# A change to a kernel

A Trainium2 kernel in raw Bass. Each change is traced through the code before it is run; then its result is given, and at the end why.

## The inputs

From the reference program:

~~~python
kernel_name = 'mk_flamingo_gated_d1_seqx_r2_4541a5'
~~~

The reference program's inputs, by name, type and shape:

~~~text
x: float32 [32, 224, 512]
ctx_768: float32 [32, 750, 384]
mask_BxS_bk0: bool [32, 224]
g_xattn: float32 [1]
g_ffn: float32 [1]
L0_xattn_Wq: float32 [512, 512]
L0_xattn_Wkv: float32 [1024, 384]
L0_ffn_w1: float32 [2048, 512]
L0_ffn_b1: float32 [2048]
L0_ffn_w2: float32 [512, 2048]
L0_ffn_b2: float32 [512]
~~~

## The kernel

This version passes the check below. Parts that the changes do not touch are left out, as marked.

~~~python
from contextlib import ExitStack
import concourse.bass as bass
from concourse import mybir
F32, F32R = mybir.dt.float32, mybir.dt.float32r
BF16, F16 = mybir.dt.bfloat16, mybir.dt.float16
I32, U8 = mybir.dt.int32, mybir.dt.uint8
ALU = mybir.AluOpType
ACT = mybir.ActivationFunctionType
AX = mybir.AxisListType
LN_EPS = 1e-5
RMS_EPS = 1e-5
CLIP = 1e-5
LEVELS = 127.0
ROUND = 12582912.0
HALF_BIAS = 1536.0
ROUND_HALF = ROUND + 0x6600
def gated_cross_attention_bit_ffn(nc, x, ctx_t, mask_row, mask_col, g_xattn, g_ffn,
                                  wq_t, wkv_t, w1_t, b1, w2_t, b2, out):
    B, S, D = x.shape
    C, M = ctx_t.shape[1], ctx_t.shape[2]
    F = w1_t.shape[1]
    H = 16
    HD = D // H
    SCALE = HD ** -0.5
    DC, CC, FC = D // 128, C // 128, F // 128
    NBLK = 4
    R = S // NBLK
    HPG = 128 // HD
    NG = H // HPG
    NP = H // 2
    PW = 2 * HD
    RP = 2 * R
    MJ = 6
    MC = M // MJ
    MH = MJ // 2
    BANK = 512
    SEGS = ((0, BANK), (BANK, M))
    QTR = 8
    NQ = B // QTR
    ROWS = B * S
    NT = ROWS // 128
    NX = 4
    FS = F // BANK
    WP = F
# ... lines 45 to 48 left out
    with outer:
        def sem(name):
            return outer.enter_context(nc.semaphore(name))
        def allocator(stack):
            return lambda name, shape, dt=F32: stack.enter_context(nc.sbuf_tensor(name, shape, dt))
        attn_d = nc.dram_tensor("attn_rows", [ROWS, D], F32, kind="Internal").ap()
        vmean_d = nc.dram_tensor("vmean_rows", [B, D], F32, kind="Internal").ap()
        x_flat = x.rearrange("b s d -> (b s) d")
        out_flat = out.rearrange("b s d -> (b s) d")
        psum = outer.enter_context(nc.psum_tensor("psum", [128, 8, BANK], F32))
# ... lines 59 to 64 left out
        w_raw = sb("w_raw", [128, 2 * DC * F])
        stage = w_raw[:, 0:DC * F]
        w_sums = sb("w_sums", [128, 2 * DC])
        w_sum = sb("w_sum", [128, 2])
        w_mean = sb("w_mean", [128, 2])
        w_scale = sb("w_scale", [128, 2])
        w_scales = sb("w_scales", [128, 2, DC])
# ... lines 72 to 122 left out
        a_wq, a_wkv, a_w1 = sem("a_wq"), sem("a_wkv"), sem("a_w1")
# ... lines 124 to 130 left out
        a_w2, a_wsum = sem("a_w2"), sem("a_wsum")
        a_wmm, a_wmean, a_wround = sem("a_wmm"), sem("a_wmean"), sem("a_wround")
# ... lines 133 to 136 left out
        class Path:
            def __init__(self, slot, blocks):
                self.sems = []
                def new(name):
                    self.sems.append(sem(f"p{slot}_{name}"))
                    return self.sems[-1]
# ... lines 143 to 158 left out
        for p in (last, rest):
            primed += p.sems
        def wait(eng, s, value):
            if any(s is t for t in primed):
                value = value + 1
            if not isinstance(value, int) or value > 0:
                eng.wait_ge(s, value)
        class Chain:
            def __init__(self, eng, name):
                self.eng, self.sem, self.n = eng, own[name], 0
            def step(self, ins):
                self.n += 1
                ins.then_inc(self.sem, 1)
                self.eng.wait_ge(self.sem, self.n)
            def end(self):
                self.eng.sem_clear(self.sem)
                self.n = 0
        class Kinds:
            def __init__(self, eng):
                self.eng, self.next = eng, eng.alloc_register("next_kind_" + eng.engine.name)
                wait(eng, a_flag, 4)
                eng.load(self.next, kind[0:1, 0:1])
            def read_ahead(self, b):
                self.eng.load(self.next, kind[0:1, bass.ds(b + 1, 1)])
            def advance(self):
                self.kind = self.eng.snap(self.next)
        def skip(eng, counts):
            for s, n, before in counts:
                wait(eng, s, before)
                eng.sem_inc(s, n)
        def batch_paths(eng, name, b, kinds, shared, first, before_rest, on_rest, after_rest, no_rest, last_block, on_none):
            def counts(p):
                return [(s, n * p.blocks, n * p.blocks * b) for s, n in p.counts[name]]
# ... lines 192 to 202 left out
            with eng.Else():
                kinds.read_ahead(b)
                skip(eng, shared + counts(last) + counts(rest))
                on_none()
        def nothing():
            pass
        def wait_alone(eng, *waits):
            for s, v in waits:
                wait(eng, s, v)
            eng.sem_inc(met[eng.engine.name], 1)
        def rows(t, b, k, n=1):
            return t[bass.ds(b * S + k * R, n * R), :]
        def one_row(t):
            return t.rearrange("(a n) -> a n", a=1)
        with nc.Block() as block:
            @block.sync
            def _(sp):
                def load_y(b):
                    sp.dma_start(y[:], ctx_t[bass.ds(b, 1)].rearrange("a (c p) m -> p (a c) m", p=128)).then_inc(a_y, 16)
                def load_x(p, b, k):
                    sp.dma_start(xa[:, p.slot, :], rows(x_flat, b, k)).then_inc(p.x, 16)
                def store(p, b, n, k):
                    wait(sp, p.on, n + 1)
                    sp.dma_start(rows(attn_d, b, k), attn[:, p.slot, :]).then_inc(p.st, 16)
# ... lines 227 to 242 left out
                def batch(b, more):
                    kinds.advance()
                    if more:
                        wait(sp, a_yl, CC * (b + 1))
                        load_y(b + 1)
                        wait_alone(sp, (last.x, 16 * (b + 1)))
                        wait_alone(sp, (last.xt, b + 1))
                        load_x(last, b + 1, NBLK - 1)
                    def on_rest(n, k):
                        wait_alone(sp, (rest.xt, n))
                        load_x(rest, b, k)
                        store(rest, b, n, k)
                    batch_paths(sp, "sp", b, kinds, [], lambda: kinds.read_ahead(b), nothing, on_rest, nothing, nothing,
                                lambda: store(last, b, b, NBLK - 1), nothing)
# ... lines 257 to 283 left out
            def _(pool):
                ch = Chain(pool, "pool")
                for s in primed:
                    pool.sem_inc(s, 1)
                pool.memset(half[:], -0.5).then_inc(a_const, 1)
                pool.memset(ones[:], 1.0).then_inc(a_const, 1)
                ch.step(pool.memset(ident[:], 0.0))
                ch.step(pool.affine_select(out=ident[:], in_=ident[:], compare_op=ALU.not_equal, fill=1.0, base=0,
                                           pattern=[[-1, 128]], channel_multiplier=1))
                pool.tensor_copy(ident_h[:], ident[:]).then_inc(a_const, 1)
                ch.end()
                def split_y(b):
                    for c in range(CC):
                        wait(pool, a_yh, CC * b + c + 1)
                        pool.tensor_tensor(y_l[:, c, :], y[:, c, :], y_h[:, c, :].bitcast(F32), ALU.subtract).then_inc(a_yl, 1)
                def rstd(p, n):
                    wait_alone(pool, (p.mv, n + 1))
                    ch.step(pool.tensor_scalar(x_var[:], x_mv[:, 1:2], 1.0, LN_EPS, ALU.mult, ALU.add))
                    pool.tensor_tensor(x_rstd[:], x_var[:], half[0:R, :], ALU.pow).then_inc(p.rstd, 1)
                    ch.end()
                def batch(b, more):
                    kinds.advance()
                    def next_y():
                        if more:
                            wait(pool, a_v, MJ * (b + 1))
                            split_y(b + 1)
                    def first():
                        kinds.read_ahead(b)
                        rstd(last, b)
                    def on_rest(n, k):
                        rstd(rest, n)
                    batch_paths(pool, "pool", b, kinds, [], first, nothing, on_rest, nothing, nothing, next_y, next_y)
                wait(pool, a_const, 3)
                split_y(0)
                kinds = Kinds(pool)
                with pool.Fori(0, NQ - 1) as q:
                    with pool.Fori(0, QTR) as t:
                        batch(pool.snap(q * QTR + t), True)
                with pool.Fori((NQ - 1) * QTR, B - 1) as b:
                    batch(b, True)
                batch(B - 1, False)
            @block.scalar
            def _(act):
                def split_y(b, c, at):
                    act.activation(y_h[:, c, :], y[:, c, :], ACT.Copy, accum_out=y_sum[:, c, at]).then_inc(a_yh, 1)
# ... lines 329 to 339 left out
                def turned(p, n):
                    wait(act, p.xt, n + 1)
                    act.activation(xn_t[:], ps_xt, ACT.Copy).then_inc(p.xe, 1)
                def heads(p, n):
                    wait(act, p.q, n + 1)
                    for i in range(HPG):
                        r = slice(HD * i, HD * i + HD)
                        act.activation(q_h[r, p.slot, :, i, :], ps_q[r], ACT.Copy, scale=SCALE).then_inc(p.qh, 1)
# ... lines 348 to 359 left out
                def k_hi(b, g):
                    wait(act, a_k, NG * b + g + 1)
                    act.activation(k_h[:, g, :], ps_score[g % 2], ACT.Copy).then_inc(a_kh, 1)
                def batch(b, more):
                    kinds.advance()
                    def next_y(c):
                        if more:
                            if c == 0:
                                wait(act, a_y, 16 * (b + 2))
                                wait(act, a_v, MJ * (b + 1))
                            split_y(b + 1, c, bass.ds(b + 1, 1))
                    def first():
                        for g in range(2, NG):
                            k_hi(b, g)
                        turned(last, b)
                        def evac_v(j):
                            wait(act, a_v, MJ * b + j + 1)
                            act.activation(v[:, j, :], ps_v[0], ACT.Copy).then_inc(a_va, 1)
                        evac_v(0)
                        kinds.read_ahead(b)
                        heads(last, b)
                        evac_v(2)
                        evac_v(4)
                    def on_rest(n, k):
                        turned(rest, n)
                        heads(rest, n)
                        wait(act, last.rows, b)
                        wait(act, rest.rows, n)
                        attend(rest, n, range(NP + 2), lambda i: None)
                    def last_block():
                        def between(i):
                            if more and i in range(2, 2 + 2 * CC, 2):
                                next_y(i // 2 - 1)
                            if more and i == NP + 1:
                                k_hi(b + 1, 0)
                        wait(act, last.rows, b)
                        attend(last, b, range(NP + 2), between)
                        if more:
                            k_hi(b + 1, 1)
                    def on_none():
                        if more:
                            for c in range(CC):
                                next_y(c)
                            for g in range(2):
                                k_hi(b + 1, g)
                    batch_paths(act, "act", b, kinds, [(a_kh, NG - 2, NG * b + 2), (a_va, MH, MH * b)], first, nothing, on_rest,
                                lambda: wait_alone(act, (rest.rows, rest.blocks * (b + 1))), nothing, last_block, on_none)
                def mean_v(q):
                    wait(act, a_vm, q + 1)
                    wait(act, a_vmd, q * 16)
                    act.activation(vmean[:], ps_vm, ACT.Copy, scale=1.0 / M).then_inc(a_vme, 1)
# ... lines 411 to 422 left out
            def _(dve):
# ... lines 424 to 442 left out
                def layer_norm(p, n, col):
                    x_rows = xa[:, p.slot, :]
                    ch.step(dve.bn_stats(x_stats[:], x_rows))
                    dve.bn_aggr(x_mv[:], x_stats[:]).then_inc(p.mv, 1)
                    wait(dve, p.rstd, n + 1)
                    ch.step(dve.tensor_tensor(x_keep[:], x_rstd[:], mcol[:, bass.ds(col, 1)], ALU.mult))
                    dve.tensor_scalar(x_rows, x_rows, x_mv[:, 0:1], x_keep[:], ALU.subtract, ALU.mult).then_inc(p.xn, 1)
                    ch.end()
                def heads(p, n):
                    for i in range(HPG):
                        r = slice(HD * i, HD * i + HD)
                        wait(dve, p.qh, HPG * n + i + 1)
                        dve.scalar_tensor_tensor(out=q_l[r, p.slot, :, i, :], in0=ps_q[r], scalar=SCALE,
                                                 in1=q_h[r, p.slot, :, i, :].bitcast(F32),
                                                 op0=ALU.mult, op1=ALU.subtract).then_inc(p.ql, 1)
                def negated_max(p, n, i):
                    wait(dve, p.s, n * NP + (i + 1))
                    dve.tensor_reduce(nmax[:, i:i + 1], ps_score[i % 2][0:RP, :], AX.X, ALU.max,
                                      negate=True).then_inc(p.max, 1)
                def attend(p, n, between):
                    n0 = dve.snap(n * NP)
# ... lines 464 to 477 left out
                    dve.tensor_tensor(attn[:, p.slot, :].rearrange("p (m e d) -> p m e d", m=NP, e=2),
                                      ps_rows.rearrange("p (m e d) -> p m e d", m=NP, e=2),
                                      rden[:].rearrange("p (e m a) -> p m e a", e=2, a=1).to_broadcast([R, NP, 2, HD]),
                                      ALU.mult).then_inc(p.on, 1)
                    ch.end()
                def k_lo(b, g):
                    wait(dve, a_kh, NG * b + g + 1)
                    dve.tensor_tensor(k_l[:, g, :], ps_score[g % 2], k_h[:, g, :].bitcast(F32), ALU.subtract).then_inc(a_kl, 1)
                for g in range(2):
                    k_lo(0, g)
                kinds = Kinds(dve)
                def batch(b, more):
                    kinds.advance()
                    def evac_v(j):
                        wait(dve, a_v, MJ * b + j + 1)
                        dve.tensor_copy(v[:, j, :], ps_v[1]).then_inc(a_vd, 1)
                    def first():
                        wait(dve, last.x, 16 * (b + 1))
                        layer_norm(last, b, b * NBLK + NBLK - 1)
                        for g in range(2, NG):
                            k_lo(b, g)
                        heads(last, b)
                        kinds.read_ahead(b)
                        evac_v(1)
                        evac_v(3)
                    def on_rest(n, k):
                        wait(dve, rest.x, 16 * (n + 1))
                        layer_norm(rest, n, b * NBLK + k)
                        heads(rest, n)
                        for i in range(2):
                            negated_max(rest, n, i)
                        attend(rest, n, lambda i: None)
                    def start_last():
                        for i in range(2):
                            negated_max(last, b, i)
                    def no_rest():
                        start_last()
                        evac_v(MJ - 1)
                    def last_block():
                        attend(last, b, lambda i: k_lo(b + 1, 0) if more and i == NP + 1 else None)
                        if more:
                            k_lo(b + 1, 1)
                    def on_none():
                        if more:
                            for g in range(2):
                                k_lo(b + 1, g)
                    batch_paths(dve, "dve", b, kinds, [(a_kl, NG - 2, NG * b + 2), (a_vd, MH, MH * b)], first,
                                lambda: evac_v(MJ - 1), on_rest,
                                start_last, no_rest, last_block, on_none)
                def sum_y(q):
                    wait(dve, a_yh, CC * QTR * (q + 1))
                    wait(dve, a_vm, q)
                    dve.tensor_copy(y_sum8[:], y_sum[:, :, bass.ds(q * QTR, QTR)]).then_inc(a_ys, 1)
                def sum_w(t):
                    wait(dve, a_w1, 16)
                    wait(dve, a_w2, 16)
                    dve.tensor_reduce(w_sums[:, bass.ds(t, 1)], w_raw[:, bass.ds(t * WP, WP)], AX.X, ALU.add,
                                      apply_absolute_value=True).then_inc(a_wsum, 1)
                def mean_w():
                    wait(dve, a_wsum, 2 * DC)
                    dve.tensor_reduce(w_sum[:], w_sums[:].rearrange("p (i c) -> p i c", i=2), AX.X, ALU.add).then_inc(a_wsum, 1)
                    wait(dve, a_wmm, 1)
                    dve.tensor_scalar(w_mean[:], ps_w, 1.0 / (F * D), CLIP, ALU.mult, ALU.max).then_inc(a_wmean, 1)
                    wait(dve, a_wmean, 1)
                    dve.reciprocal(w_scale[:], w_mean[:]).then_inc(a_wmean, 1)
                    wait(dve, a_wmean, 2)
                    for i in range(2):
                        dve.tensor_copy(w_scales[:, i, :], w_scale[:, i:i + 1].to_broadcast([128, DC])).then_inc(a_wmean, 1)
                with dve.Fori(0, NQ - 1) as q:
                    with dve.Fori(0, QTR) as t:
                        batch(dve.snap(q * QTR + t), True)
                        with dve.If(q < 1):
                            sum_w(t)
                        with dve.Else():
                            part = w_raw[:, bass.ds(t * WP, WP)]
                            with dve.If(q < 2):
                                wait(dve, a_wmean, 4)
                                dve.tensor_scalar(part, part, w_scales[:].rearrange("p i c -> p (i c)")[:, bass.ds(t, 1)], ROUND,
                                                  ALU.mult, ALU.add).then_inc(a_wround, 1)
                            with dve.Else():
                                wait(dve, a_wround, t + 1)
                                dve.tensor_scalar(part, part, ROUND - 1.0, ROUND + 1.0, ALU.max, ALU.min).then_inc(a_wround, 1)
                    sum_y(q)
                    with dve.If(q < 1):
                        mean_w()
                with dve.Fori((NQ - 1) * QTR, B - 1) as b:
                    batch(b, True)
                sum_y(NQ - 1)
                batch(B - 1, False)
            @block.tensor
            def _(pe):
                wait(pe, a_const, 3)
                wait(pe, a_wlo, 1)
                def split_product(out, h, l, rh, rl, first, last_, segs=None):
                    for n, (a, r) in enumerate(((h, rh), (h, rl), (l, rh))):
                        for s0, s1 in segs or ((None, None),):
                            mm = pe.matmul(out[:, s0:s1], a, r[:, s0:s1], start=first and n == 0, stop=last_ and n == 2)
                    return mm
                def turn(p, n):
                    wait_alone(pe, (p.xn, n + 1))
                    for c in range(DC):
                        mm = pe.transpose(ps_xt[:, R * c:R * c + R], xa[:, p.slot, 128 * c:128 * c + 128], ident[0:R, 0:R])
                    mm.then_inc(p.xt, 1)
                def query(p, n):
                    wait(pe, p.xe, n + 1)
                    for g in range(NG):
                        for c in range(DC):
                            mm = pe.matmul(ps_q[:, g, :], wq_s[:, c, 128 * g:128 * g + 128], xn_t[:, R * c:R * c + R],
                                           start=(c == 0), stop=(c == DC - 1))
                    mm.then_inc(p.q, 1)
                def scores(p, n0, i):
                    if i >= 2:
                        wait(pe, p.exp, n0 + (i - 1))
                    g, e = i // 2, 2 * (i % 2)
                    qh = q_h[:, p.slot, g, e:e + 2, :].rearrange("p e r -> p (e r)")
                    ql = q_l[:, p.slot, g, e:e + 2, :].rearrange("p e r -> p (e r)")
                    split_product(ps_score[i % 2][0:RP], qh, ql, k_h[:, g, :], k_l[:, g, :],
                                  True, True, SEGS).then_inc(p.s, 1)
                def attend(p, n, between):
                    n0 = pe.snap(n * NP)
# ... lines 598 to 632 left out
                def project_k(b, g, chunks=range(CC)):
                    for c in chunks:
                        w = slice(128 * g, 128 * g + 128)
                        mm = split_product(ps_score[g % 2], wkv_h[:, c, w], wkv_l[:, c, w],
                                           y_h[:, c, :], y_l[:, c, :], c == 0, c == CC - 1, SEGS)
                    if c == CC - 1:
                        mm.then_inc(a_k, 1)
                def batch(b, more):
                    kinds.advance()
                    def project_v(j):
                        if j < 2:
                            wait(pe, last.pd if j else last.pa, NP * b)
                        else:
                            wait(pe, a_vd if j % 2 else a_va, MH * b + j // 2)
                        for c in range(CC):
                            m = slice(MC * j, MC * j + MC)
                            mm = split_product(ps_v[j % 2], y_h[:, c, m], y_l[:, c, m],
                                               wkv_h[:, c, D:], wkv_l[:, c, D:], c == 0, c == CC - 1)
                        mm.then_inc(a_v, 1)
# ... lines 652 to 665 left out
                    def on_rest(n, k):
                        wait(pe, rest.on, n)
                        wait(pe, last.ql, HPG * (b + 1))
                        turn(rest, n)
                        query(rest, n)
                        wait(pe, rest.ql, HPG * (n + 1))
                        wait(pe, rest.exp, NP * n)
                        for i in range(2):
                            scores(rest, n * NP, i)
                        attend(rest, n, wait_v)
                    def wait_v(i):
                        if i == 2:
                            wait(pe, a_va, MH * (b + 1))
                            wait(pe, a_vd, MH * (b + 1))
                    def start_last():
                        wait(pe, last.ql, HPG * (b + 1))
                        for i in range(2):
                            scores(last, b * NP, i)
                    def after_rest():
                        wait(pe, rest.exp, NP * rest.blocks * (b + 1))
                        wait(pe, rest.pa, NP * rest.blocks * (b + 1))
                        wait(pe, rest.pd, NP * rest.blocks * (b + 1))
                        wait(pe, rest.on, rest.blocks * (b + 1))
                        start_last()
                    def no_rest():
                        start_last()
                        project_v(MJ - 1)
                    def last_block():
                        def fill(i):
                            wait_v(i)
                            if i == NP:
                                wait(pe, a_yl, CC * (b + 2))
                                wait(pe, last.exp, NP * b + NP - 1)
                                project_k(b + 1, 0)
                            elif i == NP + 2:
                                wait(pe, last.exp, NP * (b + 1))
                                project_k(b + 1, 1, (0,))
                            elif i == NP + 3:
                                project_k(b + 1, 1, (1,))
# ... lines 705 to 707 left out
                    def on_none():
                        if more:
                            wait(pe, a_yl, CC * (b + 2))
                            wait(pe, a_kl, NG * b + 2)
                            for g in range(2):
                                project_k(b + 1, g)
# ... lines 714 to 716 left out
                def mean_v(q, done):
                    wait(pe, a_ys, q + 1)
                    wait(pe, last.on, done)
                    for c in range(CC):
                        mm = pe.matmul(ps_vm, y_sum8[:, c, :], wv[:, c, :], start=(c == 0), stop=(c == CC - 1))
                    mm.then_inc(a_vm, 1)
                    wait_alone(pe, (a_vme, q + 1))
# ... lines 724 to 727 left out
                with pe.Fori(0, NQ - 1) as q:
# ... lines 729 to 731 left out
                    with pe.If(q < 1):
                        wait(pe, a_wsum, 2 * DC + 1)
                        pe.matmul(ps_w, ones[:], w_sum[:], start=True, stop=True).then_inc(a_wmm, 1)
                        wait(pe, a_wmean, 1)
                        pe.sem_inc(met["PE"], 1)
                with pe.Fori((NQ - 1) * QTR, B - 1) as b:
# ... lines 738 to 746 left out
        w_gated = sb("w_gated", [128, 1])
# ... lines 748 to 751 left out
        x1 = sb("x1", [128, NX, D])
        xc = sb("xc", [128, 2, D])
        x_st, x_mv2 = sb("x_st", [128, 6]), sb("x_mv2", [128, 2, 2])
        cols = sb("cols", [128, 2, 16])
        xq = sb("xq", [128, 2, D])
        xq_t = sb("xq_t", [128, 2, DC * 128], BF16)
        hid = sb("hid", [128, 2, F])
# ... lines 759 to 761 left out
        yo = sb("yo", [128, 2, D])
        (NEGM, FVAR, FAC, XMAX, XCLIP, XINV, XS, XDEQ, HSS, HMS, HR, HMAX, HCLIP, HINV, HS, HDEQ) = range(16)
        halves = psum[:].bitcast(F16)
        ps_ht = [halves[:, 4 + g, :] for g in range(2)]
        ps_y = psum[:, 6, :]
# ... lines 767 to 769 left out
        b_st = [sem(f"b_st{i}") for i in range(2)]
        b_const, b_wg, b_b2 = sem("b_const"), sem("b_wg"), sem("b_b2")
        b_wq1, b_wq2 = sem("b_wq1"), sem("b_wq2")
        t_x1, t_x1b = sem("t_x1"), sem("t_x1b")
        t_mv, t_fac, t_xc, t_xq = sem("t_mv"), sem("t_fac"), sem("t_xc"), sem("t_xq")
        t_xt, t_xe, t_h, t_he = sem("t_xt"), sem("t_xe"), sem("t_h"), sem("t_he")
        t_g, t_ss, t_ms, t_hr, t_hs = sem("t_g"), sem("t_ss"), sem("t_ms"), sem("t_hr"), sem("t_hs")
        t_hq, t_ht, t_ha, t_hd = sem("t_hq"), sem("t_ht"), sem("t_ha"), sem("t_hd")
        t_y, t_yo = sem("t_y"), sem("t_yo")
        def exists(k):
            return not isinstance(k, int) or 0 <= k < NT
        def is_step(s, n):
            return isinstance(s, int) and s == n
        def run_steps(eng, step):
            full = (NT - 2) // NX
            for s in range(-2, NX):
                step(s, s, 0)
            with eng.Fori(1, full) as u:
                for j in range(NX):
                    step(eng.snap(u * NX + j), j, u)
            for s in range(full * NX, NT + 1):
                step(s, s - full * NX, full)
        with nc.Block() as block:
            @block.sync
            def _(sp):
                def load(k, slot):
                    for t, src in ((xb, x_flat), (ab, attn_d)):
                        sp.dma_start(t[:, slot, :], src[bass.ds(k * 128, 128), :]).then_inc(b_ld[slot], 16)
                def store(k, half_):
                    wait(sp, t_yo, k + 1)
                    sp.dma_start(out_flat[bass.ds(k * 128, 128), :], yo[:, half_, :]).then_inc(b_st[half_], 16)
                load(0, 0)
                load(1, 1)
                sp.dma_start(b1_row[:], one_row(b1).to_broadcast([128, F])).then_inc(b_bias, 16)
                sp.dma_start(b2_row[:], one_row(b2).to_broadcast([128, D])).then_inc(b_bias, 16)
                for k in range(2, NX):
                    load(k, k)
                with sp.Fori(1, NT // NX) as u:
                    for j in range(NX):
                        wait(sp, t_x1, u * NX + j - NX + 1)
                        load(u * NX + j, j)
                        store(u * NX + j - NX, j % 2)
                for k in range(NT - NX, NT):
                    store(k, k % 2)
                for s in b_st:
                    wait(sp, s, 16 * (NT // 2))
            @block.gpsimd
            def _(pool):
                ch = Chain(pool, "pool")
                pool.memset(round_col[:, 0:1], ROUND).then_inc(b_const, 1)
                pool.memset(round_col[:, 1:2], ROUND_HALF).then_inc(b_const, 1)
                def step(s, j, u):
                    if is_step(s, 0):
                        wait(pool, b_bias, 32)
                        pool.tensor_scalar(b2_gated[:], b2_row[:], gates[:, 1:2], 1.0, ALU.mult, ALU.mult).then_inc(b_b2, 1)
                        wait(pool, b_b2, 1)
                    k = s + 2
                    if exists(k):
                        slot, c = (j + 2) % NX, cols[:, j % 2, :]
                        wait_alone(pool, (b_ld[slot], 32 * (u + (j + 2) // NX + 1)), (t_yo, k - NX + 1))
                        ch.step(pool.tensor_scalar(ab[:, slot, :], ab[:, slot, :], gates[:, 0:1], 1.0, ALU.mult, ALU.mult))
                        pool.tensor_tensor(x1[:, slot, :], xb[:, slot, :], ab[:, slot, :], ALU.add).then_inc(t_x1, 1)
                        ch.end()
                        wait_alone(pool, (t_mv, k + 1))
                        ch.step(pool.tensor_scalar(c[:, FVAR:FVAR + 1], x_mv2[:, j % 2, 1:2], 1.0 + RMS_EPS, LN_EPS * RMS_EPS,
                                                   ALU.mult, ALU.add))
                        pool.tensor_tensor(c[:, FAC:FAC + 1], c[:, FVAR:FVAR + 1], half[:], ALU.pow).then_inc(t_fac, 1)
                        ch.end()
                    if exists(s):
                        c = cols[:, j % 2, :]
                        wait(pool, t_ms, s + 1)
                        pool.tensor_tensor(c[:, HR:HR + 1], c[:, HMS:HMS + 1], half[:], ALU.pow).then_inc(t_hr, 1)
                        wait(pool, t_xq, s + 1)
                        pool.tensor_tensor(x1[:, j % NX, :], x1[:, j % NX, :], b2_gated[:], ALU.add).then_inc(t_x1b, 1)
                run_steps(pool, step)
            @block.scalar
            def _(act):
                wait(act, b_const, 2)
                w2_flat = w2_q[:].rearrange("p c n -> p (c n)")
                def step(s, j, u):
                    c = cols[:, j % 2, :]
                    if is_step(s, 0):
                        act.activation(w2_flat, w_raw[:, DC * F:], ACT.Copy, bias=-ROUND).then_inc(b_wq2, 1)
                    if exists(s):
                        for i in range(FS):
                            seg = hid[:, j % 2, BANK * i:BANK * i + BANK]
                            wait(act, t_he, FS * s + (i + 1))
                            act.activation(seg, seg, ACT.Gelu).then_inc(t_g, 1)
                    if exists(s - 1):
                        wait(act, t_ht, 2 * s)
                        act.activation(hq_t[:, (j - 1) % 2, F // 2:], ps_ht[1], ACT.Copy, bias=-HALF_BIAS).then_inc(t_ha, 1)
                    if exists(s):
                        wait(act, t_g, FS * s + FS)
                        wait(act, t_ss, s)
                        act.activation(junk[:], hid[:, j % 2, :], ACT.Square, accum_out=c[:, HSS:HSS + 1]).then_inc(t_ss, 1)
                    if exists(s + 2):
                        wait(act, t_mv, s + 3)
                        wait(act, t_xq, s + 1)
                        act.activation(xc[:, j % 2, :], x1[:, (j + 2) % NX, :], ACT.Identity,
                                       bias=c[:, NEGM:NEGM + 1]).then_inc(t_xc, 1)
                    if exists(s):
                        wait(act, t_hs, s + 1)
                        act.activation(hq[:, j % 2, :], hid[:, j % 2, :], ACT.Identity, scale=c[:, HS:HS + 1],
                                       bias=round_col[:, 1:2]).then_inc(t_hq, 1)
                run_steps(act, step)
            @block.vector
            def _(dve):
                ch = Chain(dve, "dve")
                dve.tensor_scalar(w1_q[:].rearrange("p c n -> p (c n)"), stage, ROUND, 1.0, ALU.subtract, ALU.mult).then_inc(b_wq1, 1)
                dve.tensor_tensor(w_gated[:], w_mean[:, 1:2], gates[:, 1:2], ALU.mult).then_inc(b_wg, 1)
                wait(dve, b_wg, 1)
                def step(s, j, u):
                    c, slot = cols[:, j % 2, :], (j + 2) % NX
                    if is_step(s, 0):
                        wait(dve, b_bias, 32)
                    if exists(s):
                        wait(dve, t_hq, s - 1)
                        for i in range(FS):
                            wait(dve, t_h, FS * s + (i + 1))
                            n = slice(BANK * i, BANK * i + BANK)
                            dve.scalar_tensor_tensor(out=hid[:, j % 2, n], in0=psum[:, i, :], scalar=c[:, XDEQ:XDEQ + 1],
                                                     in1=b1_row[:, n], op0=ALU.mult, op1=ALU.add).then_inc(t_he, 1)
                    if exists(s + 1):
                        wait(dve, t_xt, s + 2)
                        dve.tensor_scalar(xq_t[:, (j + 1) % 2, :], ps_x, HALF_BIAS, 1.0, ALU.subtract, ALU.mult).then_inc(t_xe, 1)
                    if exists(s - 1):
                        wait(dve, t_ht, 2 * s - 1)
                        dve.tensor_scalar(hq_t[:, (j - 1) % 2, 0:F // 2], ps_ht[0], HALF_BIAS, 1.0,
                                          ALU.subtract, ALU.mult).then_inc(t_hd, 1)
                    if exists(s + 2):
                        wait(dve, t_x1, s + 3)
                        ch.step(dve.bn_stats(x_st[:], x1[:, slot, :]))
                        ch.step(dve.bn_aggr(x_mv2[:, j % 2, :], x_st[:]))
                        dve.tensor_scalar(c[:, NEGM:NEGM + 1], x_mv2[:, j % 2, 0:1], -1.0, None, ALU.mult).then_inc(t_mv, 1)
                        ch.end()
                    if exists(s):
                        wait(dve, t_g, FS * s + FS)
                        ch.step(dve.tensor_reduce(c[:, HMAX:HMAX + 1], hid[:, j % 2, :], AX.X, ALU.max, apply_absolute_value=True))
                        wait(dve, t_ss, s + 1)
                        dve.tensor_scalar(c[:, HMS:HMS + 1], c[:, HSS:HSS + 1], 1.0 / F, RMS_EPS, ALU.mult, ALU.add).then_inc(t_ms, 1)
                    if exists(s + 2):
                        wait(dve, t_xc, s + 3)
                        ch.step(dve.tensor_reduce(c[:, XMAX:XMAX + 1], xc[:, j % 2, :], AX.X, ALU.max, apply_absolute_value=True))
                    if exists(s):
                        wait(dve, t_hr, s + 1)
                        ch.step(dve.tensor_scalar(c[:, HCLIP:HCLIP + 1], c[:, HMAX:HMAX + 1], c[:, HR:HR + 1], CLIP, ALU.mult, ALU.max))
                        ch.step(dve.reciprocal(c[:, HINV:HINV + 1], c[:, HCLIP:HCLIP + 1]))
                        dve.tensor_scalar(c[:, HS:HS + 1], c[:, HINV:HINV + 1], LEVELS, c[:, HR:HR + 1], ALU.mult, ALU.mult).then_inc(t_hs, 1)
                        ch.step(dve.tensor_scalar(c[:, HDEQ:HDEQ + 1], c[:, HCLIP:HCLIP + 1], 1.0 / LEVELS, w_gated[:], ALU.mult, ALU.mult))
                    if exists(s + 2):
                        wait(dve, t_fac, s + 3)
                        ch.step(dve.tensor_scalar(c[:, XCLIP:XCLIP + 1], c[:, XMAX:XMAX + 1], c[:, FAC:FAC + 1], CLIP, ALU.mult, ALU.max))
                        ch.step(dve.reciprocal(c[:, XINV:XINV + 1], c[:, XCLIP:XCLIP + 1]))
                        ch.step(dve.tensor_scalar(c[:, XDEQ:XDEQ + 1], c[:, XCLIP:XCLIP + 1], 1.0 / LEVELS, w_mean[:, 0:1], ALU.mult, ALU.mult))
                        ch.step(dve.tensor_scalar(c[:, XS:XS + 1], c[:, XINV:XINV + 1], LEVELS, c[:, FAC:FAC + 1], ALU.mult, ALU.mult))
                        wait(dve, t_xt, s + 1)
                        dve.tensor_scalar(xq[:, j % 2, :], xc[:, j % 2, :], c[:, XS:XS + 1], ROUND_HALF, ALU.mult, ALU.add).then_inc(t_xq, 1)
                    ch.end()
                    if exists(s - 1):
                        p = (j - 1) % 2
                        wait(dve, t_y, s)
                        wait(dve, t_x1b, s)
                        wait(dve, b_st[p], 16 * (2 * u + (j - 3) // 2 + 1))
                        dve.scalar_tensor_tensor(out=yo[:, p, :], in0=ps_y, scalar=cols[:, p, HDEQ:HDEQ + 1],
                                                 in1=x1[:, (j - 1) % NX, :], op0=ALU.mult, op1=ALU.add).then_inc(t_yo, 1)
                run_steps(dve, step)
            @block.tensor
            def _(pe):
                def low_halves(t, n):
                    return t.bitcast(F16).rearrange("p (n e) -> p n e", e=2)[:, 128 * n:128 * n + 128, 0]
                def step(s, j, u):
                    if exists(s):
                        if is_step(s, 0):
                            wait(pe, b_wq1, 1)
                        wait(pe, t_xe, s + 1)
                        for i in range(FS):
                            wait(pe, t_he, FS * s + (i + 1 - FS))
                            for c in range(DC):
                                mm = pe.matmul(psum[:, i, :], xq_t[:, j % 2, 128 * c:128 * c + 128],
                                               w1_q[:, c, BANK * i:BANK * i + BANK], start=(c == 0), stop=(c == DC - 1))
                            mm.then_inc(t_h, 1)
                    if exists(s + 1):
                        wait(pe, t_xq, s + 2)
                        wait(pe, t_xe, s + 1)
                        for c in range(DC):
                            mm = pe.transpose(ps_x[:, 128 * c:128 * c + 128], low_halves(xq[:, (j + 1) % 2, :], c), ident_h[:])
                        mm.then_inc(t_xt, 1)
                    if exists(s - 1):
                        p = (j - 1) % 2
                        wait(pe, t_hq, s)
                        for g, read in enumerate((t_hd, t_ha)):
                            wait(pe, read, s - 1)
                            for c in range(FC // 2):
                                mm = pe.transpose(ps_ht[g][:, 128 * c:128 * c + 128],
                                                  low_halves(hq[:, p, :], FC // 2 * g + c), ident_h[:])
                            mm.then_inc(t_ht, 1)
                        wait(pe, t_yo, s - 1)
                        if is_step(s, 1):
                            wait(pe, b_wq2, 1)
                        for c in range(FC):
                            if c % (FC // 2) == 0:
                                wait(pe, t_ha if c else t_hd, s)
                            mm = pe.matmul(ps_y, hq_t[:, p, 128 * c:128 * c + 128], w2_q[:, c, :],
                                           start=(c == 0), stop=(c == FC - 1))
                        mm.then_inc(t_y, 1)
                run_steps(pe, step)
_LAUNCH = ("x", "ctx_t", "mask_row", "mask_col", "g_xattn", "g_ffn", "wq_t", "wkv_t", "w1_t", "b1", "w2_t", "b2")
def kernel(x, ctx_768, mask_BxS_bk0, g_xattn, g_ffn, L0_xattn_Wq, L0_xattn_Wkv,
# ... lines 978 to 990 left out
    for name in _LAUNCH:
        a = np.ascontiguousarray(laid_out[name])
        arrays["in_" + name] = a
        args.append(nc.dram_tensor("in_" + name, a.shape, mybir.dt.from_np(a.dtype), kind="ExternalInput").ap())
    out = nc.dram_tensor("out_rows", x.shape, F32, kind="ExternalOutput").ap()
# ... lines 996 to 999 left out
~~~

## The check

Each version is built for the chip and then run in the instruction-level simulator with its race detector on. The run must end, and the outputs must be finite and agree with the reference within bounds. A version can fail by a data race, a semaphore race, a deadlock, NaN or inf, wrong values, a read of memory that it has not written, or a refusal by the build. The simulator fills memory that was never written with NaN and refuses most reads of bytes that still belong to an earlier tile. The race detector takes semaphore waits and drains, with what follows from them, as order. Queue order serves between TensorE's matmuls and transposes, except in the row-tile case below; on another engine it does not order a compute instruction's write after an earlier compute instruction's read, whatever the distance. It also counts as data races, when nothing orders them, two engines on one PSUM bank and 32-partition quadrant, reads included; two matmuls from different row tiles of one tiling mode into one bank and quadrant; and two Pool instructions in which different Q7 cores both read or both write the same 16 partitions, the cores being counted from each operand's start partition. A wait on an engine's compute instruction covers its earlier compute instructions. Most reads of SBUF or PSUM bytes last written under another tensor's name are refused, padding included.

## Change 1, to the kernel above

~~~diff
--- before.py
+++ after.py
@@ -170,6 +170,12 @@
                 self.n += 1
                 ins.then_inc(self.sem, 1)
                 self.eng.wait_ge(self.sem, self.n)
+            def start(self, ins):
+                self.n += 1
+                ins.then_inc(self.sem, 1)
+                return self.n
+            def after(self, n):
+                self.eng.wait_ge(self.sem, n)
             def end(self):
                 self.eng.sem_clear(self.sem)
                 self.n = 0
@@ -486,7 +492,7 @@
                 for g in range(2):
                     k_lo(0, g)
                 kinds = Kinds(dve)
-                def batch(b, more):
+                def batch(b, more, weights=nothing):
                     kinds.advance()
                     def evac_v(j):
                         wait(dve, a_v, MJ * b + j + 1)
@@ -499,6 +505,7 @@
                         heads(last, b)
                         kinds.read_ahead(b)
                         evac_v(1)
+                        weights()
                         evac_v(3)
                     def on_rest(n, k):
                         wait(dve, rest.x, 16 * (n + 1))
@@ -518,6 +525,7 @@
                         if more:
                             k_lo(b + 1, 1)
                     def on_none():
+                        weights()
                         if more:
                             for g in range(2):
                                 k_lo(b + 1, g)
@@ -528,11 +536,21 @@
                     wait(dve, a_yh, CC * QTR * (q + 1))
                     wait(dve, a_vm, q)
                     dve.tensor_copy(y_sum8[:], y_sum[:, :, bass.ds(q * QTR, QTR)]).then_inc(a_ys, 1)
-                def sum_w(t):
-                    wait(dve, a_w1, 16)
-                    wait(dve, a_w2, 16)
-                    dve.tensor_reduce(w_sums[:, bass.ds(t, 1)], w_raw[:, bass.ds(t * WP, WP)], AX.X, ALU.add,
-                                      apply_absolute_value=True).then_inc(a_wsum, 1)
+                def weights(q, t):
+                    part = w_raw[:, bass.ds(t * WP, WP)]
+                    with dve.If(q < 1):
+                        wait(dve, a_w1, 16)
+                        wait(dve, a_w2, 16)
+                        dve.tensor_reduce(w_sums[:, bass.ds(t, 1)], part, AX.X, ALU.add,
+                                          apply_absolute_value=True).then_inc(a_wsum, 1)
+                    with dve.Else():
+                        with dve.If(q < 2):
+                            wait(dve, a_wmean, 4)
+                            dve.tensor_scalar(part, part, w_scales[:].rearrange("p i c -> p (i c)")[:, bass.ds(t, 1)], ROUND,
+                                              ALU.mult, ALU.add).then_inc(a_wround, 1)
+                        with dve.Else():
+                            wait(dve, a_wround, t + 1)
+                            dve.tensor_scalar(part, part, ROUND - 1.0, ROUND + 1.0, ALU.max, ALU.min).then_inc(a_wround, 1)
                 def mean_w():
                     wait(dve, a_wsum, 2 * DC)
                     dve.tensor_reduce(w_sum[:], w_sums[:].rearrange("p (i c) -> p i c", i=2), AX.X, ALU.add).then_inc(a_wsum, 1)
@@ -545,18 +563,7 @@
                         dve.tensor_copy(w_scales[:, i, :], w_scale[:, i:i + 1].to_broadcast([128, DC])).then_inc(a_wmean, 1)
                 with dve.Fori(0, NQ - 1) as q:
                     with dve.Fori(0, QTR) as t:
-                        batch(dve.snap(q * QTR + t), True)
-                        with dve.If(q < 1):
-                            sum_w(t)
-                        with dve.Else():
-                            part = w_raw[:, bass.ds(t * WP, WP)]
-                            with dve.If(q < 2):
-                                wait(dve, a_wmean, 4)
-                                dve.tensor_scalar(part, part, w_scales[:].rearrange("p i c -> p (i c)")[:, bass.ds(t, 1)], ROUND,
-                                                  ALU.mult, ALU.add).then_inc(a_wround, 1)
-                            with dve.Else():
-                                wait(dve, a_wround, t + 1)
-                                dve.tensor_scalar(part, part, ROUND - 1.0, ROUND + 1.0, ALU.max, ALU.min).then_inc(a_wround, 1)
+                        batch(dve.snap(q * QTR + t), True, lambda: weights(q, t))
                     sum_y(q)
                     with dve.If(q < 1):
                         mean_w()
@@ -775,7 +782,7 @@
         t_xt, t_xe, t_h, t_he = sem("t_xt"), sem("t_xe"), sem("t_h"), sem("t_he")
         t_g, t_ss, t_ms, t_hr, t_hs = sem("t_g"), sem("t_ss"), sem("t_ms"), sem("t_hr"), sem("t_hs")
         t_hq, t_ht, t_ha, t_hd = sem("t_hq"), sem("t_ht"), sem("t_ha"), sem("t_hd")
-        t_y, t_yo = sem("t_y"), sem("t_yo")
+        t_y, t_ye, t_yo = sem("t_y"), sem("t_ye"), sem("t_yo")
         def exists(k):
             return not isinstance(k, int) or 0 <= k < NT
         def is_step(s, n):
@@ -787,7 +794,7 @@
             with eng.Fori(1, full) as u:
                 for j in range(NX):
                     step(eng.snap(u * NX + j), j, u)
-            for s in range(full * NX, NT + 1):
+            for s in range(full * NX, NT + 2):
                 step(s, s - full * NX, full)
         with nc.Block() as block:
             @block.sync
@@ -823,6 +830,9 @@
                         wait(pool, b_bias, 32)
                         pool.tensor_scalar(b2_gated[:], b2_row[:], gates[:, 1:2], 1.0, ALU.mult, ALU.mult).then_inc(b_b2, 1)
                         wait(pool, b_b2, 1)
+                    if exists(s - 2):
+                        wait(pool, t_ye, s - 1)
+                        pool.tensor_tensor(yo[:, j % 2, :], yo[:, j % 2, :], x1[:, (j - 2) % NX, :], ALU.add).then_inc(t_yo, 1)
                     k = s + 2
                     if exists(k):
                         slot, c = (j + 2) % NX, cols[:, j % 2, :]
@@ -835,6 +845,8 @@
                                                    ALU.mult, ALU.add))
                         pool.tensor_tensor(c[:, FAC:FAC + 1], c[:, FVAR:FVAR + 1], half[:], ALU.pow).then_inc(t_fac, 1)
                         ch.end()
+                        wait_alone(pool, (t_xq, s + 1))
+                        pool.tensor_scalar(xc[:, j % 2, :], x1[:, slot, :], c[:, NEGM:NEGM + 1], 1.0, ALU.add, ALU.mult).then_inc(t_xc, 1)
                     if exists(s):
                         c = cols[:, j % 2, :]
                         wait(pool, t_ms, s + 1)
@@ -862,15 +874,15 @@
                         wait(act, t_g, FS * s + FS)
                         wait(act, t_ss, s)
                         act.activation(junk[:], hid[:, j % 2, :], ACT.Square, accum_out=c[:, HSS:HSS + 1]).then_inc(t_ss, 1)
-                    if exists(s + 2):
-                        wait(act, t_mv, s + 3)
-                        wait(act, t_xq, s + 1)
-                        act.activation(xc[:, j % 2, :], x1[:, (j + 2) % NX, :], ACT.Identity,
-                                       bias=c[:, NEGM:NEGM + 1]).then_inc(t_xc, 1)
                     if exists(s):
                         wait(act, t_hs, s + 1)
                         act.activation(hq[:, j % 2, :], hid[:, j % 2, :], ACT.Identity, scale=c[:, HS:HS + 1],
                                        bias=round_col[:, 1:2]).then_inc(t_hq, 1)
+                    if exists(s - 1):
+                        p = (j - 1) % 2
+                        wait(act, t_y, s)
+                        wait(act, b_st[p], 16 * (2 * u + (j - 3) // 2 + 1))
+                        act.activation(yo[:, p, :], ps_y, ACT.Copy, scale=cols[:, p, HDEQ:HDEQ + 1]).then_inc(t_ye, 1)
                 run_steps(act, step)
             @block.vector
             def _(dve):
@@ -902,36 +914,49 @@
                         ch.step(dve.bn_aggr(x_mv2[:, j % 2, :], x_st[:]))
                         dve.tensor_scalar(c[:, NEGM:NEGM + 1], x_mv2[:, j % 2, 0:1], -1.0, None, ALU.mult).then_inc(t_mv, 1)
                         ch.end()
-                    if exists(s):
+                    hidden, ahead = exists(s), exists(s + 2)
+                    if hidden:
                         wait(dve, t_g, FS * s + FS)
-                        ch.step(dve.tensor_reduce(c[:, HMAX:HMAX + 1], hid[:, j % 2, :], AX.X, ALU.max, apply_absolute_value=True))
+                        hmax = ch.start(dve.tensor_reduce(c[:, HMAX:HMAX + 1], hid[:, j % 2, :], AX.X, ALU.max,
+                                                          apply_absolute_value=True))
                         wait(dve, t_ss, s + 1)
                         dve.tensor_scalar(c[:, HMS:HMS + 1], c[:, HSS:HSS + 1], 1.0 / F, RMS_EPS, ALU.mult, ALU.add).then_inc(t_ms, 1)
-                    if exists(s + 2):
+                    if ahead:
                         wait(dve, t_xc, s + 3)
-                        ch.step(dve.tensor_reduce(c[:, XMAX:XMAX + 1], xc[:, j % 2, :], AX.X, ALU.max, apply_absolute_value=True))
-                    if exists(s):
+                        xmax = ch.start(dve.tensor_reduce(c[:, XMAX:XMAX + 1], xc[:, j % 2, :], AX.X, ALU.max,
+                                                          apply_absolute_value=True))
+                    if hidden:
                         wait(dve, t_hr, s + 1)
-                        ch.step(dve.tensor_scalar(c[:, HCLIP:HCLIP + 1], c[:, HMAX:HMAX + 1], c[:, HR:HR + 1], CLIP, ALU.mult, ALU.max))
-                        ch.step(dve.reciprocal(c[:, HINV:HINV + 1], c[:, HCLIP:HCLIP + 1]))
+                        ch.after(hmax)
+                        hclip = ch.start(dve.tensor_scalar(c[:, HCLIP:HCLIP + 1], c[:, HMAX:HMAX + 1], c[:, HR:HR + 1], CLIP,
+                                                           ALU.mult, ALU.max))
+                    if ahead:
+                        wait(dve, t_fac, s + 3)
+                        ch.after(xmax)
+                        xclip = ch.start(dve.tensor_scalar(c[:, XCLIP:XCLIP + 1], c[:, XMAX:XMAX + 1], c[:, FAC:FAC + 1], CLIP,
+                                                           ALU.mult, ALU.max))
+                    if hidden:
+                        ch.after(hclip)
+                        hinv = ch.start(dve.reciprocal(c[:, HINV:HINV + 1], c[:, HCLIP:HCLIP + 1]))
+                    if ahead:
+                        ch.after(xclip)
+                        xinv = ch.start(dve.reciprocal(c[:, XINV:XINV + 1], c[:, XCLIP:XCLIP + 1]))
+                    if hidden:
+                        dve.tensor_scalar(c[:, HDEQ:HDEQ + 1], c[:, HCLIP:HCLIP + 1], 1.0 / LEVELS, w_gated[:], ALU.mult, ALU.mult)
+                        ch.after(hinv)
                         dve.tensor_scalar(c[:, HS:HS + 1], c[:, HINV:HINV + 1], LEVELS, c[:, HR:HR + 1], ALU.mult, ALU.mult).then_inc(t_hs, 1)
-                        ch.step(dve.tensor_scalar(c[:, HDEQ:HDEQ + 1], c[:, HCLIP:HCLIP + 1], 1.0 / LEVELS, w_gated[:], ALU.mult, ALU.mult))
-                    if exists(s + 2):
-                        wait(dve, t_fac, s + 3)
-                        ch.step(dve.tensor_scalar(c[:, XCLIP:XCLIP + 1], c[:, XMAX:XMAX + 1], c[:, FAC:FAC + 1], CLIP, ALU.mult, ALU.max))
-                        ch.step(dve.reciprocal(c[:, XINV:XINV + 1], c[:, XCLIP:XCLIP + 1]))
-                        ch.step(dve.tensor_scalar(c[:, XDEQ:XDEQ + 1], c[:, XCLIP:XCLIP + 1], 1.0 / LEVELS, w_mean[:, 0:1], ALU.mult, ALU.mult))
-                        ch.step(dve.tensor_scalar(c[:, XS:XS + 1], c[:, XINV:XINV + 1], LEVELS, c[:, FAC:FAC + 1], ALU.mult, ALU.mult))
+                    if ahead:
+                        ch.after(xinv)
+                        xs = ch.start(dve.tensor_scalar(c[:, XS:XS + 1], c[:, XINV:XINV + 1], LEVELS, c[:, FAC:FAC + 1],
+                                                        ALU.mult, ALU.mult))
+                        xdeq = ch.start(dve.tensor_scalar(c[:, XDEQ:XDEQ + 1], c[:, XCLIP:XCLIP + 1], 1.0 / LEVELS, w_mean[:, 0:1],
+                                                          ALU.mult, ALU.mult))
                         wait(dve, t_xt, s + 1)
+                        ch.after(xs)
                         dve.tensor_scalar(xq[:, j % 2, :], xc[:, j % 2, :], c[:, XS:XS + 1], ROUND_HALF, ALU.mult, ALU.add).then_inc(t_xq, 1)
-                    ch.end()
-                    if exists(s - 1):
-                        p = (j - 1) % 2
-                        wait(dve, t_y, s)
-                        wait(dve, t_x1b, s)
-                        wait(dve, b_st[p], 16 * (2 * u + (j - 3) // 2 + 1))
-                        dve.scalar_tensor_tensor(out=yo[:, p, :], in0=ps_y, scalar=cols[:, p, HDEQ:HDEQ + 1],
-                                                 in1=x1[:, (j - 1) % NX, :], op0=ALU.mult, op1=ALU.add).then_inc(t_yo, 1)
+                        ch.after(xdeq)
+                    if hidden or ahead:
+                        ch.end()
                 run_steps(dve, step)
             @block.tensor
             def _(pe):
@@ -963,7 +988,7 @@
                                 mm = pe.transpose(ps_ht[g][:, 128 * c:128 * c + 128],
                                                   low_halves(hq[:, p, :], FC // 2 * g + c), ident_h[:])
                             mm.then_inc(t_ht, 1)
-                        wait(pe, t_yo, s - 1)
+                        wait(pe, t_ye, s - 1)
                         if is_step(s, 1):
                             wait(pe, b_wq2, 1)
                         for c in range(FC):
~~~

### Trace

1. Hunks in order.
 - `Chain` gains `start` (increment, no wait) and `after` (wait for a count).
 - Phase one, DVE: the weight work on `w_raw` moves from after `batch` into `first` (between `evac_v(1)` and `evac_v(3)`) and `on_none`. `sum_w` folds into `weights(q, t)`.
 - `t_ye` is added, and the tail of `run_steps` grows to s = NT+1.
 - Pool gains the in-place `yo += x1` for row s-2 (`t_yo`) and the `xc` write (`t_xc`).
 - ACT loses `xc` and gains `yo = ps_y * HDEQ` (`t_ye`).
 - DVE's two `cols` chains are interleaved. Its output step goes, and with it the waits on `t_y`, `t_x1b` and `b_st`.
 - PE waits on `t_ye` before refilling `ps_y`.

2. Chain counts. With both rows present: hmax=1, xmax=2, hclip=3, xclip=4, hinv=5, xinv=6, xs=7, xdeq=8. Is `sem_clear` ordered after every increment? `ch.after(xdeq)` waits for 8. At s = NT-2 and NT-1 only hmax, hclip, hinv exist, and `ch.after(hinv)` waits for the last. At s = -2 and -1 the xdeq wait is last again. At NT and NT+1 there is no start and no end. The bn part ends its own chain first. The counts are sound.

3. DVE operands. HCLIP reads HMAX after `ch.after(hmax)` and HR after `t_hr`. HDEQ reads HCLIP after `ch.after(hclip)`. HS reads HINV after its wait. XS and XDEQ read after xinv and xclip. `xq` reads XS after `ch.after(xs)`. The XDEQ write for row s+2 overwrites the value that the `t_he` instructions of step s read; the wait `t_g, FS*s+FS` orders it through ACT. HDEQ and HS have no chain count, but the later xs wait covers them, and the last two rows have no later write of the same parity.

4. HDEQ now crosses to ACT. It is issued before the HS instruction that raises `t_hs`, and ACT waits for `t_hs, s+1` in step s, before the `yo` instruction of step s+1. The overwrite at DVE step s+2 follows a wait on row s+2's Gelus, which ACT issues after that read. Ordered both ways. Copy with a `[128,1]` scale is within what the Trainium skill's ScalarE page gives for ACTIVATE, and PSUM is readable there.

5. `xc` on Pool. Row s+2 goes to `xc[:, j % 2]`, last read for row s; `wait_alone(pool, (t_xq, s + 1))` covers that read. NEGM is covered by the earlier `t_mv, k+1`. NEGM's overwrite at DVE step s+2 follows DVE's `t_xc, s+3` of step s. Pool's x1 write reaches the `xc` read through `t_x1` and `t_mv`. Operands are all SBUF.

6. `ps_y` and `yo`. PE refills row s-1 after `t_ye, s-1`, which is row s-2's evacuation. ACT writes `yo[p]` after row s-3's store: s=3 gives 16*(0+0+1)=16, s=1 and 2 give 0. With NT a multiple of 4, s=NT has j=4, giving 16*(2*full+1), the odd rows through NT-3. Pool adds after `t_ye, s-1`, and SP stores after `t_yo`.

7. Is there a cycle? Pool step s waits for ACT's evacuation at step s-1. That needs HS(s-1), which on DVE follows `t_xc` for row s+1 and HR(s-1), both of Pool step s-1. Inside a step, Pool gives x1, FAC, `xc`, then HR, and HMS precedes DVE's `t_xc` wait. Row s's `xq` comes from DVE step s-2. Store r needs Pool step r+2; load r+5 queues behind it, and Pool needs that load at step r+3. No cycle.

8. x1 slot reuse. Pool step s reads row s-2's slot in the add, then waits for `t_yo, k-NX+1` = s-1, which that add raises, before writing row s+2 there. Closed.

9. x1's bias add. Pool step s writes `x1[:, j % NX, :]` with `b2_gated` and raises `t_x1b`. Pool step s+2 reads the same bytes in the `yo` add. The sole printed wait on `t_x1b` was in DVE's removed block; `wait(pool, t_ye, s - 1)` replaces it. What orders write before read? For s up to NT-4, Pool step s+1 still has row s+3, and its `ch.step` waits on a later Pool instruction. That covers the bias add.

10. Row NT-3: step NT-2 has no row k. HR(NT-2) is issued after the bias add; DVE waits for it, then HS raises `t_hs` to NT-1, which ACT awaits before `t_ye` NT-2. Covered. Row NT-2 closes the same way through HR(NT-1) and `t_ye` NT-1.

11. Row NT-1: the bias add is issued after HR(NT-1) in step NT-1. Step NT has no k and no s; its one Pool instruction is the add for row NT-2. Step NT+1 waits for `t_ye` = NT and reads x1 row NT-1. Does `t_ye` = NT imply the bias add? ACT's last evacuation waits for `t_y` = NT and the store of row NT-3. The former goes through PE, ACT, DVE and HR(NT-1), which precedes the bias add. The latter goes through the `yo` add of row NT-3, issued at the start of step NT-1, also before it. The add for row NT-2 raises `t_yo`, but Pool has no wait on that afterwards. Nothing orders the pair by semaphore.

12. Does Pool's queue suffice? The Trainium skill's GPSIMD page says consecutive Pool instructions are no barrier between cores; here each core reads its own partitions. Yet the check's order comes from waits and drains, with queue order granted to TensorE. A read after a write with one instruction between remains unordered by that account, though how strictly the detector counts that distance is not settled.

13. Phase one. `weights` runs once per batch, in `first` or `on_none`, if the left-out lines of `batch_paths` call one of them on each path. q=0 gives 8 sums = 2*DC before `mean_w`; q=1 waits for `a_wmean` 4, all raised by `mean_w` after q=0; q=2 waits for `a_wround, t+1`. Where the w1 and w2 loads are issued is left out; if they precede batch 0, the earlier place is harmless.

14. Weighing. Arithmetic, chain counts and progress close. What remains is the last row tile: the bias add into x1 and the `yo` add that reads it are unordered once DVE's `t_x1b` wait is gone. The values would most likely still come out right, so the forecast is a reported data race, with doubt over same-engine read-after-write treatment.

Verdict before the run: it fails with a data race (chance of passing: 42 in 100).

### Result

The version failed with a data race.

~~~text
RaceCondition: Single-core race (core 0)
READ(x1) without proper synchronization with prior op WRITE(x1) which is Pool instruction #617, but this READ is only synchronized with Pool instructions through #616.
Prior Instruction I-6333 :  PL TensorTensor wait:S[t_xq]>=56 out=[dt.float32@x1_set+1536:[[2048, 128], [1, 512]]] in=[dt.float32@x1_set+1536:[[2048, 128], [1, 512]], dt.float32@b2_gated_set:[[512, 128], [1, 512]]] op=AluOpType.add  update:S[t_x1b]++1
Current Instruction I-6337 :  PL TensorTensor wait:S[t_ye]>=56 out=[dt.float32@yo_set+512:[[1024, 128], [1, 512]]] in=[dt.float32@yo_set+512:[[1024, 128], [1, 512]], dt.float32@x1_set+1536:[[2048, 128], [1, 512]]] op=AluOpType.add  update:S[t_yo]++1
~~~

## Trying a fix

Step 11 found it. Pool instruction #617, I-6333, is row NT-1's bias add, raising `t_x1b`; I-6337 reads that x1 slot after `t_ye>=56`, synchronized only through #616. Removing DVE's `t_x1b` wait exposed it, so Pool's `yo` add needs its row's count, s-1.

~~~diff
--- before.py
+++ after.py
@@ -832,4 +832,5 @@
                         wait(pool, b_b2, 1)
                     if exists(s - 2):
+                        wait(pool, t_x1b, s - 1)
                         wait(pool, t_ye, s - 1)
                         pool.tensor_tensor(yo[:, j % 2, :], yo[:, j % 2, :], x1[:, (j - 2) % NX, :], ALU.add).then_inc(t_yo, 1)
~~~

Row s-2's bias add raises `t_x1b` to s-1, so the new wait orders that write before the `yo` add, up to s = NT+1 with count NT. The producer was issued at Pool step s-2, so no cycle arises. The count may already be one higher, by an increment from the same engine issued after the counted ones, which should be accepted. A second fault hidden behind this last row tile is unlikely, since the run reached its end region. Chance of passing: 90 in 100.

The patched version passed the check.

The pass confirms that the pair is ordered; the patched version was not run on a chip. The patch cures the fault: the wait names the bias add that wrote the row. It keeps both moved operations on Pool and gives up no printed overlap, since that bias add is issued two steps earlier in the same queue. No other printed place needs the wait.

## Why change 1 failed

The deciding rule is the check's: on Pool, only waits and drains, with what follows from them, order this read after the write. Before the change, `wait(dve, t_x1b, s)` ordered the bias add before DVE's read. Whether a chip would be harmed is unclear: both adds start at the same partition, and the Trainium skill's GPSIMD page describes stale reads across different cores.

The trace in hindsight. The forecast was right. Step 11 decided it, by finding how far back `t_ye` = NT reaches on the last row. Step 10's closing of rows NT-3 and NT-2 recounts correctly.

Step 13 is too broad in "`weights` runs once per batch": only the call in the nested `Fori` passes it; `batch(b, True)` in the tail and `batch(B - 1, False)` use the default `nothing`. Its argument also rested on the left-out part of `batch_paths` and on the unseen weight loads.

Step 12's open doubt is settled for the detector: one instruction between the two does not count as order. The pass of the patched version also shows no second fault in the simulator.

To carry over. When a read moves to the engine that produced its data, and that engine is not TensorE, keep the wait on that producer's semaphore unless another wait or a drain covers the write on every trip. Test the last loop trips, where waits on later instructions that happened to cover the write no longer exist.
